# A change to a kernel

A Trainium2 kernel in raw Bass. Each change is traced through the code before it is run; then its result is given, and at the end why.

## The inputs

From the reference program:

~~~python
kernel_name = 'mk_adj_resnorm_d2_adj_256_8a5bd3'
~~~

The reference program's inputs, by name, type and shape:

~~~text
x: float32 [8, 2048, 256]
adj: int32 [2048, 2048]
L0_gnn_Wq: float32 [256, 256]
L0_gnn_bq: float32 [256]
L0_gnn_Wk: float32 [256, 256]
L0_gnn_bk: float32 [256]
L0_gnn_Wv: float32 [256, 256]
L0_gnn_bv: float32 [256]
L0_gnn_Wo: float32 [256, 256]
L0_gnn_bo: float32 [256]
L0_gnn_gamma: float32 [256]
L0_gnn_beta: float32 [256]
L1_gnn_W: float32 [256, 256]
L1_gnn_a: float32 [512, 1]
~~~

## The kernel

This version passes the check below. Parts that the changes do not touch are left out, as marked.

~~~python
from contextlib import ExitStack
import concourse.bass as bass
from concourse import mybir
ALU = mybir.AluOpType
ACT = mybir.ActivationFunctionType
F32 = mybir.dt.float32
F32R = mybir.dt.float32r
BF16 = mybir.dt.bfloat16
I32 = mybir.dt.int32
I8 = mybir.dt.int8
P = 128
HEADS = 4
CLIP = 10.0
EPS = 1e-5
ALPHA = 0.2
BIG = 1.0e38
CW = 512
RING = 8
LAG = 4
SEG = 256
def layer0(nc, x, xT, adjT, wqT, wkT, wvT, woT, bq, bk, bv, bo, gamma, beta, x1):
    B, N, F = x.shape
    KB = F // P
    DH = F // HEADS
    PAIRS = HEADS // 2
    JB = N // P
    NC = N // CW
    T = CW // P
    ROUNDS = NC * PAIRS
# ... lines 30 to 63 stand in the diff
        def sem(name):
            return ctx.enter_context(nc.semaphore(name))
        clip_hi = sb("clip_hi", [P, JB, N], I8)
        x_cols = sb("x_cols", [P, KB, N])
        k_split = sb("k_split", [P, HEADS, N], F32R)
        v_rows = sb("v_rows", [P, JB, F])
        q_hi = sb("q_hi", [P, 2, HEADS, CW], F32R)
        q_lo = sb("q_lo", [P, 2, HEADS, CW], F32R)
        probs = sb("probs", [P, RING, 2, CW])
        psums = sb("psums", [P, 2, 2, CW])
        inv_den = sb("inv_den", [P, 2, CW])
        seg_ctx = sb("seg_ctx", [P, 2, CW])
        ctx_t = sb("ctx_t", [P, 2, PAIRS, CW])
        x_rows = sb("x_rows", [P, 2, T, F])
        res = sb("res", [P, 2, T, F])
        wq = sb("wq", [P, KB, F])
        wk = sb("wk", [P, KB, F])
        wv = sb("wv", [P, KB, F])
        wo = sb("wo", [P, KB, F])
        bq_c = sb("bq_c", [P, PAIRS])
        bk_c = sb("bk_c", [P, PAIRS])
        bv_r = sb("bv_r", [P, F])
        bo_r = sb("bo_r", [P, F])
        gamma_r = sb("gamma_r", [P, F])
        beta_r = sb("beta_r", [P, F])
        ones = sb("ones", [P, HALF])
        bn = sb("bn", [P, 2, T, 6])
# ... lines 91 to 96 left out
        sc_ps = ctx.enter_context(nc.psum_tensor("sc_ps", [P, 2, 2, CW], F32))
        ctx_ps = ctx.enter_context(nc.psum_tensor("ctx_ps", [P, 2, CW], F32))
        den_ps = ctx.enter_context(nc.psum_tensor("den_ps", [P, CW], F32))
        prj_ps = ctx.enter_context(nc.psum_tensor("prj_ps", [P, CW], F32))
        s_w = sem("weights_loaded")
        s_adj = [sem(f"adj_loaded{i}") for i in range(4)]
        s_flag = sem("adj_flagged")
        s_ones = sem("ones_set")
        s_xT = sem("x_cols_loaded")
        s_x = [sem("x_rows_loaded0"), sem("x_rows_loaded1")]
        s_xfree = sem("x_rows_used")
        s_fill = sem("slot_filled")
        s_read = sem("slot_read")
        s_khi = sem("k_hi_ready")
        s_klo = sem("k_lo_ready")
        s_v = sem("v_ready")
        s_prj = sem("prj_filled")
        s_prjfree = sem("prj_read")
        s_qhi = sem("q_hi_ready")
        s_qlo = sem("q_lo_ready")
        s_exp = sem("probs_ready")
        s_pv = sem("context_added")
        s_pool = sem("segment_summed")
        s_den = sem("den_ready")
        s_ln = sem("den_logged")
        s_inv = sem("den_inverted")
        s_norm = sem("segment_normed")
        s_acc = sem("segment_added")
        s_xb = sem("x_plus_bo")
        s_xbeta = sem("x_plus_beta")
        s_bn = [sem("stats_1"), sem("stats_2")]
        s_ag = [sem("mean_var_1"), sem("mean_var_2")]
        s_ve = [sem("var_eps_1"), sem("var_eps_2")]
        s_pw = [sem("rstd_1"), sem("rstd_2")]
        s_rs = [sem("nmr_1"), sem("nmr_2")]
        s_n = [sem("normed_1"), sem("normed_2")]
        s_gam = sem("times_gamma")
        s_z = sem("plus_x")
        s_x1 = [sem("x1_stored0"), sem("x1_stored1")]
        def head_rows(hh):
            return slice(HALF * hh, HALF * hh + HALF)
        stage = probs[:, :, :, :].rearrange("p (s a) h i -> p s (a h i)", s=4).bitcast(I32)
        adj_v = adjT.rearrange("(q a p) (c i) -> c q p a i", p=P, a=4, i=CW)
        block = ctx.enter_context(nc.Block())
        @block.sync
        def _(sp):
            for w, d in ((wk, wkT), (wv, wvT), (wq, wqT), (wo, woT)):
                sp.dma_start(w[:, :, :], d.rearrange("(k p) o -> p k o", p=P)).then_inc(s_w, 16)
            sp.dma_start(x_cols[:, :, :], xT[0].rearrange("(k p) n -> p k n", p=P)).then_inc(s_xT, 16)
            for i in range(NC * 4):
                if i >= 4:
                    sp.wait_ge(s_flag, 2 * (i - 3))
# ... lines 149 to 179 stand in the diff
            pool.memset(minus_half[:, :], -0.5).then_inc(s_ones, 1)
            pool.wait_ge(s_ones, 2)
# ... lines 182 to 219 stand in the diff
                act.dma_start(t[:, :], d.partition_broadcast(P)).then_inc(s_w, 16)
            with nc.allow_non_contiguous_dma(reason="256 biases, once"):
                act.dma_start(bq_c[:, :], bq.rearrange("(k p) -> p k", p=P)).then_inc(s_w, 16)
# ... lines 223 to 275 stand in the diff
                    norm(b, NC - 2, t, 1)
# ... lines 277 to 282 stand in the diff
            pe.sem_inc(s_den, 2)
# ... lines 284 to 381 stand in the diff
            dve.sem_inc(s_prjfree, 1)
            dve.sem_inc(s_norm, 2)
# ... lines 384 to 546 stand in the diff
                offset(b, c - 1, 1)
                add_beta(b, c, 0)
                add_beta(b, c, 1)
# ... lines 550 to 557 stand in the diff
                    times_gamma(b, c, half)
# ... lines 559 to 567 stand in the diff
    JB = N // P
    NC = N // CW
    T = CW // P
    STEPS = NC * JB
    ERING = 8
    AHEAD = 3
    OUT_BANKS = 6
    TU, SU, WU = KB * NC, NC, JB
    USES = TU + SU + WU
    use_at = {u + 2 if u < TU + SU else 14 + (u - TU - SU) * 27 // JB: u for u in range(USES)}
    TAKEN = 4
    assert len(use_at) == USES and max(use_at) + TAKEN < STEPS - AHEAD
    assert NC * T == JB and B % 2 == 0 and B >= 4
    LATE = 3
    def max_at(j):
        return 21 + j * 27 // JB
    ROWS_AT = (53, 55, 57, 59)
    def count(b, per, n=0):
        i, s = b
        return i * (2 * per) + (s * per + n)
    def of_batch(d, b):
        i, s = b
        return d.rearrange("(i s) n f -> i s n f", s=2)[i + s // 2, s % 2]
    def following(b):
        return b[0], b[1] + 1
    def chunk_before(b, c):
        return (b, c - 1) if c else ((b[0], b[1] - 1), NC - 1)
    def run(engine, steps, prologue, tail):
        prologue()
        steps((0, 0), [0], False, True)
        with engine.Fori(0, B // 2 - 1) as i:
# ... lines 599 to 606 left out
    with ExitStack() as ctx:
        def sb(name, shape, dt=F32):
            return ctx.enter_context(nc.sbuf_tensor(name, shape, dt))
        def sem(name):
            return ctx.enter_context(nc.semaphore(name))
        mask = sb("mask", [P, JB, N], BF16)
        x_in = sb("x_in", [P, JB, F])
        x_cols = sb("x1_cols", [P, KB, N])
# ... lines 615 to 631 left out
        bn = sb("bn1", [P, T, 6])
# ... lines 633 to 640 left out
        stage = e[:, :, :].rearrange("p (s a) i -> p s (a i)", s=2).bitcast(I32)
        prep_ps = ctx.enter_context(nc.psum_tensor("prep_ps", [P, 2, CW], F32))
        out_ps = ctx.enter_context(nc.psum_tensor("out_ps", [P, OUT_BANKS, CW], F32))
        s_w = sem("b_weights_loaded")
        s_adj = [sem(f"b_adj_loaded{i}") for i in range(2)]
# ... lines 646 to 649 left out
        s_x = sem("x1_loaded")
# ... lines 651 to 670 left out
        s_bn = sem("b_stats")
        s_ag = sem("b_mean_var")
        s_ve = sem("b_var_eps")
        s_pw = sem("b_rstd")
        s_rs = sem("b_nmr")
# ... lines 676 to 717 left out
            def tail(b):
                store_chunk(b, NC - 1)
                for s in s_st:
                    sp.wait_ge(s, 16 + 16 * B * NC // 2)
# ... lines 722 to 745 left out
            def inverse_deviation(b, c):
                pool.wait_ge(s_ve, count(b, NC, c + 1))
                pool.tensor_tensor(rstd[:, :], var_eps[:, :], minus_half[:, :], ALU.pow).then_inc(s_pw, 1)
            def prologue():
                for j in range(JB):
                    if j % 4 == 0:
                        pool.wait_ge(s_mask, NC * (j // 4 + 1))
                    diag = mask[:, j, j * P:(j + 1) * P]
                    pool.affine_select(out=diag, in_=diag, compare_op=ALU.not_equal, fill=0.0,
                                       base=0, pattern=[[-1, P]], channel_multiplier=1).then_inc(s_diag, 1)
                reduce((0, 0))
# ... lines 757 to 763 left out
            def tail(b):
                residual(b, NC - 1)
                inverse_deviation(b, NC - 1)
# ... lines 767 to 814 left out
            def prologue():
                for u in range(USES):
                    take((0, 0), u)
                for n in range(AHEAD):
                    low_side((0, 0), n)
# ... lines 820 to 839 left out
            def tail(b):
                scale_h(b, NC - 1)
                exp_h(b, NC - 1)
                for t in range(T):
                    norm_h(b, NC - 1, t)
# ... lines 845 to 873 left out
            def prologue():
                for u in range(USES):
                    prepare((0, 0), u)
# ... lines 877 to 952 left out
            def invert(b, c):
                dve.wait_ge(s_mm, count(b, STEPS, ERING + (c + 1) * JB))
                for t in BANK_ORDER:
                    dve.reciprocal(rden[:, c % 2, t:t + 1], out_ps[:, bank(c, t), F:F + 1]).then_inc(s_rd, 1)
# ... lines 957 to 960 left out
            def stats(b, c, t):
                dve.wait_ge(s_r, count(b, NC, c + 1))
                dve.bn_stats(bn[:, t, :], h[:, c % 2, t, :]).then_inc(s_bn, 1)
            def variance(b, c):
                dve.wait_ge(s_bn, count(b, NC * T, T * (c + 1)))
                dve.memset(tick[:, :], 0.0)
                for t in range(T):
                    dve.bn_aggr(mv[:, t, :], bn[:, t, :]).then_inc(s_ag, 1)
                dve.wait_ge(s_ag, count(b, NC * T, T * (c + 1)))
                dve.tensor_scalar(var_eps[:, :], mv[:, :, 1], EPS, None, ALU.add).then_inc(s_ve, 1)
            def offset(b, c):
                dve.wait_ge(s_pw, count(b, NC, c + 1))
                dve.scalar_tensor_tensor(out=nmr[:, :], in0=mv[:, :, 0], scalar=-1.0, in1=rstd[:, :],
                                         op0=ALU.mult, op1=ALU.mult).then_inc(s_rs, 1)
# ... lines 975 to 1030 left out
            def tail(b):
                c = NC - 1
                invert(b, c)
                elu(b, c)
                for t in range(T):
                    stats(b, c, t)
                variance(b, c)
                offset(b, c)
            run(dve, steps, prologue, tail)
def build(nc, x, xT, adjT, wqT, wkT, wvT, woT, bq, bk, bv, bo, gamma, beta, W, a, out):
    x1 = nc.dram_tensor("x1", tuple(x.shape), F32, kind="Internal").ap()
# ... lines 1042 to 1065 left out
~~~

## The check

Each version is built for the chip and then run in the instruction-level simulator with its race detector on. The run must end, and the outputs must be finite and agree with the reference within bounds. A version can fail by a data race, a semaphore race, a deadlock, NaN or inf, wrong values, a read of memory that it has not written, or a refusal by the build. The simulator fills memory that was never written with NaN and refuses most reads of bytes that still belong to an earlier tile. The race detector takes semaphore waits and drains, with what follows from them, as order. Queue order serves between TensorE's matmuls and transposes, except in the row-tile case below; on another engine it does not order a compute instruction's write after an earlier compute instruction's read, whatever the distance. It also counts as data races, when nothing orders them, two engines on one PSUM bank and 32-partition quadrant, reads included; two matmuls from different row tiles of one tiling mode into one bank and quadrant; and two Pool instructions in which different Q7 cores both read or both write the same 16 partitions, the cores being counted from each operand's start partition. A wait on an engine's compute instruction covers its earlier compute instructions. Most reads of SBUF or PSUM bytes last written under another tensor's name are refused, padding included.

## Change 1, to the kernel above

~~~diff
--- before.py
+++ after.py
@@ -30,34 +30,47 @@
     STEPS = ROUNDS * JB
     HALF = P // 2
     LIM = CLIP * DH ** 0.5
-    KU = NC
-    VU = JB // T
-    USES = KU + VU + STEPS
     SJ = SEG // P
     SEGS = STEPS // SJ
     RSEGS = JB // SJ
     D_AT, I_AT, M_AT, A_AT = 5, 5, 7, 3
-    assert SJ == 2
-    PRJ = PAIRS * NC + T * NC
-    q_use, wo_use, count = {}, {}, 0
-    for p in range(PAIRS):
-        q_use[0, p] = count
-        count += 1
-    for c in range(NC):
+    VU = JB // 2
+    V_AHEAD = VU - 3
+    assert SJ == 2 and NC == 4 and JB == 16 and B >= 2
+    uses = {(0, 0): ("v", 5), (0, 1): ("k", 0, 1), (0, 3): ("v", 6), (0, 4): ("k", 1, 1), (0, 6): ("v", 7),
+            (0, 7): ("k", 2, 1), (0, 9): ("k", 3, 1), (1, 0): ("q", 1, 0), (1, 6): ("q", 1, 1)}
+    for c in range(1, NC):
         if c + 1 < NC:
-            q_use[c + 1, 0] = count
-            count += 1
-        if c >= 1:
-            for t in range(T):
-                wo_use[c - 1, t] = count
-                count += 1
-        if c + 1 < NC:
-            q_use[c + 1, 1] = count
-            count += 1
-    for t in range(T):
-        wo_use[NC - 1, t] = count
-        count += 1
-    assert count == PRJ
+            uses.update({(PAIRS * c + p, 0): ("q", c + 1, p) for p in range(PAIRS)})
+    uses.update({(PAIRS * c, 11 + t): ("o", t) for c in range(NC) for t in range(T)})
+    NEXT = {(6, 0): ("q", 0, 0), (6, 6): ("q", 0, 1), (7, 0): ("k", 0, 0), (7, 2): ("k", 1, 0),
+            (7, 4): ("k", 2, 0), (7, 6): ("k", 3, 0), (7, 7): ("v", 0), (7, 9): ("v", 1), (7, 11): ("v", 2),
+            (7, 13): ("v", 3), (7, 15): ("v", 4)}
+    order = sorted([*uses, *NEXT])
+    PRJ = len(order)
+    FIRST = len(NEXT)
+    LAST = B * PRJ
+    def count(b, per, n=0):
+        i, s = b
+        return i * per + (s * per + n)
+    def batch_of(d, b):
+        return d[b[0] + b[1]] if b[1] else d[b[0]]
+    def following(b):
+        return b[0], b[1] + 1
+    def back(b, n, per):
+        return (b, n) if n >= 0 else ((b[0], b[1] - 1), n + per)
+    def use_number(b, at):
+        return count(b, PRJ, FIRST + order.index(at))
+    def run(engine, prologue, chunk, tail):
+        prologue()
+        for c in range(2):
+            chunk((0, 0), c, c, True)
+        with engine.Fori(0, B - 1) as i:
+            for s, c in ((0, 2), (0, 3), (1, 0), (1, 1)):
+                chunk((i, s), c, 2, True)
+        for c in (2, 3):
+            chunk((B - 1, 0), c, 2, False)
+        tail((B - 1, 0))
     with ExitStack() as ctx:
         def sb(name, shape, dt=F32):
             return ctx.enter_context(nc.sbuf_tensor(name, shape, dt))
@@ -149,31 +162,27 @@
                 sp.dma_start(stage[:, i % 4, :].rearrange("p (a i) -> p a i", a=4),
                              adj_v[i // 4, i % 4]).then_inc(s_adj[i % 4], 16)
             def load_rows(b, c):
-                sp.wait_ge(s_xfree, b * NC + c + 1)
-                sp.dma_start(x_rows[:, c % 2, :, :], x[b, c * CW:(c + 1) * CW, :]
+                sp.wait_ge(s_xfree, count(b, NC, c + 1))
+                sp.dma_start(x_rows[:, c % 2, :, :], batch_of(x, b)[c * CW:(c + 1) * CW, :]
                              .rearrange("(t p) f -> p t f", p=P)).then_inc(s_x[c % 2], 16)
             def store_x1(b, c):
-                sp.wait_ge(s_n[1], (b * NC + c) * T + T)
-                sp.dma_start(x1[b, c * CW:(c + 1) * CW, :].rearrange("(t p) f -> p t f", p=P),
+                sp.wait_ge(s_n[1], count(b, NC * T, (c + 1) * T))
+                sp.dma_start(batch_of(x1, b)[c * CW:(c + 1) * CW, :].rearrange("(t p) f -> p t f", p=P),
                              res[:, c % 2, :, :]).then_inc(s_x1[c % 2], 16)
-            def batch(b, last):
-                load_rows(b, 0)
-                load_rows(b, 1)
-                load_rows(b, 2)
-                store_x1(b, 0)
-                load_rows(b, 3)
-                if not last:
-                    sp.wait_ge(s_prj, b * PRJ + q_use[NC - 1, 1] + 1)
-                    sp.dma_start(x_cols[:, :, :], xT[b + 1].rearrange("(k p) n -> p k n", p=P))\
-                      .then_inc(s_xT, 16)
-                store_x1(b, 1)
-                store_x1(b, 2)
-                store_x1(b, 3)
-            with sp.Fori(0, B - 1) as b:
-                batch(b, False)
-            batch(B - 1, True)
-            for s in s_x1:
-                sp.wait_ge(s, 16 + 16 * B * NC // 2)
+            def chunk(b, c, prev, more):
+                load_rows(b, c)
+                if prev == 2:
+                    store_x1(*back(b, c - 2, NC))
+                if c == 2 and more:
+                    sp.wait_ge(s_prj, use_number(b, (5, 0)) + 1)
+                    sp.dma_start(x_cols[:, :, :], batch_of(xT, following(b))
+                                 .rearrange("(k p) n -> p k n", p=P)).then_inc(s_xT, 16)
+            def tail(b):
+                store_x1(b, NC - 2)
+                store_x1(b, NC - 1)
+                for s in s_x1:
+                    sp.wait_ge(s, 16 + 16 * B * NC // 2)
+            run(sp, lambda: None, chunk, tail)
         @block.gpsimd
         def _(pool):
             pool.memset(ones[:, :], 1.0).then_inc(s_ones, 1)
@@ -182,38 +191,40 @@
             pool.sem_inc(s_acc, 2)
             pool.sem_inc(s_pool, RING // SJ)
             def inverse_deviation(b, c, which):
-                pool.wait_ge(s_ve[which], b * NC + c + 1)
+                pool.wait_ge(s_ve[which], count(b, NC, c + 1))
                 pool.tensor_tensor(rstd[:, which, :], var_eps[:, which, :], minus_half[:, :], ALU.pow)\
                     .then_inc(s_pw[which], 1)
             def add_segment(b, q):
                 r, k = divmod(q, RSEGS)
                 c, p = divmod(r, PAIRS)
-                pool.wait_ge(s_norm, 2 + b * SEGS + q + 1)
-                pool.wait_ge(s_acc, 2 + b * SEGS + q)
+                pool.wait_ge(s_norm, count(b, SEGS, 2 + q + 1))
+                pool.wait_ge(s_acc, count(b, SEGS, 2 + q))
                 if k == 0:
                     pool.sem_inc(s_acc, 1)
                     return
                 pool.tensor_tensor(ctx_t[:, c % 2, p, :], ctx_t[:, c % 2, p, :], seg_ctx[:, q % 2, :],
                                    ALU.add).then_inc(s_acc, 1)
-            with pool.Fori(0, B) as b:
-                for q in range(SEGS):
-                    r, k = divmod(q, RSEGS)
-                    c, p = divmod(r, PAIRS)
-                    pool.wait_ge(s_den, b * SEGS + q + 1)
-                    pool.wait_ge(s_exp, b * STEPS + SJ * (q + 1))
-                    pool.tensor_tensor(psums[:, q % 2, :, :], probs[:, (SJ * q) % RING, :, :],
-                                       probs[:, (SJ * q + 1) % RING, :, :], ALU.add).then_inc(s_pool, 1)
-                    if q >= A_AT:
-                        add_segment(b, q - A_AT)
-                    if k == 1 and p == 1 and c >= 1:
-                        inverse_deviation(b, c - 1, 0)
-                    if k == 1 and p == 0 and c >= 2:
-                        inverse_deviation(b, c - 2, 1)
+            def chunk(b, c, prev, more):
+                for p in range(PAIRS):
+                    for k in range(RSEGS):
+                        q = (PAIRS * c + p) * RSEGS + k
+                        pool.wait_ge(s_den, count(b, SEGS, q + 1))
+                        pool.wait_ge(s_exp, count(b, STEPS, SJ * (q + 1)))
+                        pool.tensor_tensor(psums[:, q % 2, :, :], probs[:, (SJ * q) % RING, :, :],
+                                           probs[:, (SJ * q + 1) % RING, :, :], ALU.add).then_inc(s_pool, 1)
+                        if prev or q >= A_AT:
+                            add_segment(*back(b, q - A_AT, SEGS))
+                        if k == 1 and p == 1 and prev:
+                            inverse_deviation(*back(b, c - 1, NC), 0)
+                        if k == 1 and p == 0 and prev == 2:
+                            inverse_deviation(*back(b, c - 2, NC), 1)
+            def tail(b):
                 inverse_deviation(b, NC - 2, 1)
                 for q in range(SEGS - A_AT, SEGS):
                     add_segment(b, q)
                 inverse_deviation(b, NC - 1, 0)
                 inverse_deviation(b, NC - 1, 1)
+            run(pool, lambda: None, chunk, tail)
         @block.scalar
         def _(act):
             for t, d in ((bv_r, bv), (bo_r, bo), (gamma_r, gamma), (beta_r, beta)):
@@ -223,53 +234,66 @@
                 act.dma_start(bk_c[:, :], bk.rearrange("(k p) -> p k", p=P)).then_inc(s_w, 16)
             act.preload_act_table_set("natural_log_exp_and_others")
             act.wait_ge(s_w, 160)
-            def split_q_hi(b, c, p, k):
+            def k_hi(c, p):
+                for hh in range(2):
+                    r = head_rows(hh)
+                    act.activation(k_split[r, 2 * p + hh, c * CW:(c + 1) * CW], prj_ps[r, :], ACT.Identity,
+                                   bias=bk_c[r, p:p + 1]).then_inc(s_khi, 1)
+            def q_hi_part(c, p, k):
                 hh, d = ((0, 0), (0, 1), (1, 1), (1, 0))[k]
-                if k == 0:
-                    act.wait_ge(s_prj, b * PRJ + q_use[c, p] + 1)
                 r = head_rows(hh)
                 act.activation(q_hi[head_rows(d), c % 2, 2 * p + hh, :], prj_ps[r, :], ACT.Identity,
                                bias=bq_c[r, p:p + 1]).then_inc(s_qhi, 1)
             def norm(b, c, t, which):
                 if t == 0:
-                    act.wait_ge(s_rs[which], b * NC + c + 1)
+                    act.wait_ge(s_rs[which], count(b, NC, c + 1))
                     if which == 1:
-                        act.wait_ge(s_z, 2 * (b * NC + c) + 2)
+                        act.wait_ge(s_z, count(b, 2 * NC, 2 * c + 2))
                 act.activation(res[:, c % 2, t, :], res[:, c % 2, t, :], ACT.Identity,
                                scale=rstd[:, which, t:t + 1], bias=nmr[:, which, t:t + 1])\
                    .then_inc(s_n[which], 1)
             def invert(b, q):
-                act.wait_ge(s_den, 2 + b * SEGS + q + 1)
-                act.wait_ge(s_norm, b * SEGS + q + 1)
+                act.wait_ge(s_den, count(b, SEGS, 2 + q + 1))
+                act.wait_ge(s_norm, count(b, SEGS, q + 1))
                 act.activation(inv_den[:, q % 2, :], den_ps[:, :], ACT.Ln).then_inc(s_ln, 1)
-                act.wait_ge(s_ln, 1 + b * SEGS + q + 1)
+                act.wait_ge(s_ln, count(b, SEGS, 1 + q + 1))
                 act.activation(inv_den[:, q % 2, :], inv_den[:, q % 2, :], ACT.Exp, scale=-1.0)\
                    .then_inc(s_inv, 1)
-            with act.Fori(0, B) as b:
-                for c in range(NC):
-                    u = c
-                    act.wait_ge(s_fill, b * USES + u + 1)
-                    for h in range(HEADS):
-                        r = head_rows(h % 2)
-                        act.activation(k_split[r, h, c * CW:(c + 1) * CW], sc_ps[r, u % 2, h // 2, :],
-                                       ACT.Identity, bias=bk_c[r, h // 2:h // 2 + 1]).then_inc(s_khi, 1)
-                for p in range(PAIRS):
-                    for k in range(4):
-                        split_q_hi(b, 0, p, k)
-                for n in range(STEPS):
-                    r, j = divmod(n, JB)
-                    c, p = divmod(r, PAIRS)
-                    act.wait_ge(s_read, 2 + b * USES + KU + VU + n + 1)
-                    act.activation(probs[:, n % RING, :, :], probs[:, n % RING, :, :], ACT.Exp,
-                                   scale=DH ** -0.5).then_inc(s_exp, 1)
-                    if n >= I_AT and (n - I_AT) % SJ == 0:
-                        invert(b, (n - I_AT) // SJ)
-                    if c + 1 < NC and j <= 3:
-                        split_q_hi(b, c + 1, p, j)
-                    if c >= 1 and p == 1 and j in (4, 5, 7, 8):
-                        norm(b, c - 1, (4, 5, 7, 8).index(j), 0)
-                    if c >= 2 and p == 0 and j in (4, 5, 7, 8):
-                        norm(b, c - 2, (4, 5, 7, 8).index(j), 1)
+            def prologue():
+                for u, at in enumerate(NEXT):
+                    kind, *which = NEXT[at]
+                    act.wait_ge(s_prj, u + 1)
+                    if kind == "k":
+                        k_hi(*which)
+                    if kind == "q":
+                        for k in range(4):
+                            q_hi_part(*which, k)
+            def chunk(b, c, prev, more):
+                for r in (PAIRS * c, PAIRS * c + 1):
+                    for j in range(JB):
+                        p, n = r % PAIRS, r * JB + j
+                        act.wait_ge(s_read, count(b, STEPS, 2 + n + 1))
+                        act.activation(probs[:, n % RING, :, :], probs[:, n % RING, :, :], ACT.Exp,
+                                       scale=DH ** -0.5).then_inc(s_exp, 1)
+                        if (prev or n >= I_AT) and (n - I_AT) % SJ == 0:
+                            at, m = back(b, n - I_AT, STEPS)
+                            invert(at, m // SJ)
+                        for later in range(2):
+                            at = (r, j - later)
+                            if at in uses or more and at in NEXT:
+                                kind, *which = uses[at] if at in uses else NEXT[at]
+                                if kind in "kq" and later == 0:
+                                    act.wait_ge(s_prj, use_number(b, at) + 1)
+                                if kind == "k" and later == 0:
+                                    k_hi(*which)
+                                if kind == "q":
+                                    q_hi_part(*which, 2 * later)
+                                    q_hi_part(*which, 2 * later + 1)
+                        if prev and p == 1 and j in (4, 5, 7, 8):
+                            norm(*back(b, c - 1, NC), (4, 5, 7, 8).index(j), 0)
+                        if prev == 2 and p == 0 and j in (4, 5, 7, 8):
+                            norm(*back(b, c - 2, NC), (4, 5, 7, 8).index(j), 1)
+            def tail(b):
                 for q in range((STEPS - I_AT + 1) // SJ, SEGS):
                     invert(b, q)
                 for t in range(T):
@@ -277,6 +301,7 @@
                 for which in range(2):
                     for t in range(T):
                         norm(b, NC - 1, t, which)
+            run(act, prologue, chunk, tail)
         @block.tensor
         def _(pe):
             pe.sem_inc(s_pv, RING)
@@ -284,98 +309,107 @@
             pe.sem_inc(s_ln, 1)
             pe.wait_ge(s_w, 160)
             pe.wait_ge(s_ones, 1)
-            def project_q(b, c, p):
-                u = q_use[c, p]
-                pe.wait_ge(s_prjfree, b * PRJ + u + 1)
-                for k in range(KB):
-                    last = pe.matmul(prj_ps[:, :], wq[:, k, p * P:(p + 1) * P],
-                                     x_cols[:, k, c * CW:(c + 1) * CW], start=(k == 0), stop=(k == KB - 1))
-                last.then_inc(s_prj, 1)
-            def project_out(b, c, t):
-                u = wo_use[c, t]
-                pe.wait_ge(s_prjfree, b * PRJ + u + 1)
-                if t == 0:
-                    pe.wait_ge(s_acc, 2 + b * SEGS + PAIRS * RSEGS * (c + 1))
-                for k in range(KB):
-                    last = pe.matmul(prj_ps[:, 0:F], ctx_t[:, c % 2, k, t * P:(t + 1) * P], wo[:, k, :],
-                                     start=(k == 0), stop=(k == KB - 1))
+            def project(b, kind, which, number):
+                pe.wait_ge(s_prjfree, number + 1)
+                if kind == "k":
+                    c, p = which
+                    for k in range(KB):
+                        last = pe.matmul(prj_ps[:, :], wk[:, k, p * P:(p + 1) * P],
+                                         x_cols[:, k, c * CW:(c + 1) * CW], start=(k == 0), stop=(k == KB - 1))
+                if kind == "q":
+                    c, p = which
+                    for k in range(KB):
+                        last = pe.matmul(prj_ps[:, :], wq[:, k, p * P:(p + 1) * P],
+                                         x_cols[:, k, c * CW:(c + 1) * CW], start=(k == 0), stop=(k == KB - 1))
+                if kind == "v":
+                    g, = which
+                    for t in range(2):
+                        for k in range(KB):
+                            last = pe.matmul(prj_ps[:, t * F:(t + 1) * F],
+                                             x_cols[:, k, (2 * g + t) * P:(2 * g + t + 1) * P], wv[:, k, :],
+                                             start=(k == 0), stop=(k == KB - 1))
+                if kind == "o":
+                    (at, c), t = b, which[0]
+                    if t == 0:
+                        pe.wait_ge(s_acc, count(at, SEGS, 2 + PAIRS * RSEGS * (c + 1)))
+                    for k in range(KB):
+                        last = pe.matmul(prj_ps[:, 0:F], ctx_t[:, c % 2, k, t * P:(t + 1) * P], wo[:, k, :],
+                                         start=(k == 0), stop=(k == KB - 1))
                 last.then_inc(s_prj, 1)
             def scores(b, n):
                 r, j = divmod(n, JB)
                 c, p = divmod(r, PAIRS)
-                u = KU + VU + n
                 if j == 0:
-                    pe.wait_ge(s_qlo, b * 8 * NC + 8 * c + 4 * (p + 1))
-                    pe.wait_ge(s_qhi, b * 8 * NC + 8 * c + 4 * (p + 1))
-                pe.wait_ge(s_read, b * USES + u + 1)
+                    pe.wait_ge(s_qlo, count(b, 8 * NC, 8 * c + 4 * (p + 1)))
+                    pe.wait_ge(s_qhi, count(b, 8 * NC, 8 * c + 4 * (p + 1)))
+                    if c == 0:
+                        pe.wait_ge(s_khi, count(b, 4 * NC, 2 * NC * (p + 1)))
+                        pe.wait_ge(s_klo, count(b, 4 * NC, 2 * NC * (p + 1)))
+                pe.wait_ge(s_read, count(b, STEPS, n + 1))
                 for hh in range(2):
                     h = 2 * p + hh
                     lhs = k_split[:, h, j * P:(j + 1) * P]
-                    pe.matmul(sc_ps[:, u % 2, hh, :], lhs, q_hi[:, c % 2, h, :], start=True, stop=False)
-                    last = pe.matmul(sc_ps[:, u % 2, hh, :], lhs, q_lo[:, c % 2, h, :],
+                    pe.matmul(sc_ps[:, n % 2, hh, :], lhs, q_hi[:, c % 2, h, :], start=True, stop=False)
+                    last = pe.matmul(sc_ps[:, n % 2, hh, :], lhs, q_lo[:, c % 2, h, :],
                                      start=False, stop=True)
                 last.then_inc(s_fill, 1)
             def context(b, n):
                 r, j = divmod(n, JB)
                 p, q = r % PAIRS, n // SJ
+                if r == 0 and j % 2 == 0:
+                    pe.wait_ge(s_v, count(b, VU, j // 2 + 1))
                 if n % SJ == 0:
-                    pe.wait_ge(s_norm, b * SEGS + q + 1)
-                pe.wait_ge(s_exp, b * STEPS + n + 1)
+                    pe.wait_ge(s_norm, count(b, SEGS, q + 1))
+                pe.wait_ge(s_exp, count(b, STEPS, n + 1))
                 for hh in range(2):
                     h = 2 * p + hh
                     last = pe.matmul(ctx_ps[head_rows(hh), q % 2, :], v_rows[:, j, h * DH:(h + 1) * DH],
                                      probs[:, n % RING, hh, :], start=(n % SJ == 0), stop=(n % SJ == SJ - 1))
                 last.then_inc(s_pv, 1)
             def denominator(b, q):
-                pe.wait_ge(s_pool, RING // SJ + b * SEGS + q + 1)
-                pe.wait_ge(s_ln, b * SEGS + q + 1)
+                pe.wait_ge(s_pool, count(b, SEGS, RING // SJ + q + 1))
+                pe.wait_ge(s_ln, count(b, SEGS, q + 1))
                 for hh in range(2):
                     last = pe.matmul(den_ps[head_rows(hh), :], ones[:, :], psums[:, q % 2, hh, :],
                                      start=True, stop=True)
                 last.then_inc(s_den, 1)
-            with pe.Fori(0, B) as b:
-                pe.wait_ge(s_xT, 16 * b + 16)
-                for c in range(NC):
-                    u = c
-                    pe.wait_ge(s_read, b * USES + u + 1)
-                    for p in range(PAIRS):
-                        for k in range(KB):
-                            last = pe.matmul(sc_ps[:, u % 2, p, :], wk[:, k, p * P:(p + 1) * P],
-                                             x_cols[:, k, c * CW:(c + 1) * CW],
-                                             start=(k == 0), stop=(k == KB - 1))
-                    last.then_inc(s_fill, 1)
-                for g in range(VU):
-                    u = KU + g
-                    pe.wait_ge(s_read, b * USES + u + 1)
-                    v_ps = sc_ps[:, u % 2, :, :].rearrange("p h (t f) -> p (h t) f", f=F)
-                    for t in range(T):
-                        for k in range(KB):
-                            last = pe.matmul(v_ps[:, t, :], x_cols[:, k, (g * T + t) * P:(g * T + t + 1) * P],
-                                             wv[:, k, :], start=(k == 0), stop=(k == KB - 1))
-                    last.then_inc(s_fill, 1)
-                for p in range(PAIRS):
-                    project_q(b, 0, p)
-                pe.wait_ge(s_khi, 4 * NC * (b + 1))
-                pe.wait_ge(s_klo, 4 * NC * (b + 1))
-                pe.wait_ge(s_v, VU * (b + 1))
-                for n in range(STEPS):
-                    r, j = divmod(n, JB)
-                    c, p = divmod(r, PAIRS)
-                    scores(b, n)
-                    if n >= LAG:
-                        context(b, n - LAG)
-                    if c + 1 < NC and j == 0:
-                        project_q(b, c + 1, p)
-                    if n >= D_AT and (n - D_AT) % SJ == 0:
-                        denominator(b, (n - D_AT) // SJ)
-                    if c >= 1 and p == 0 and 11 <= j <= 14:
-                        project_out(b, c - 1, j - 11)
+            def prologue():
+                pe.wait_ge(s_xT, 16)
+                for u, at in enumerate(NEXT):
+                    kind, *which = NEXT[at]
+                    project(None, kind, which, u)
+            def chunk(b, c, prev, more):
+                for r in (PAIRS * c, PAIRS * c + 1):
+                    for j in range(JB):
+                        n = r * JB + j
+                        scores(b, n)
+                        if prev or n >= LAG:
+                            context(*back(b, n - LAG, STEPS))
+                        if (prev or n >= D_AT) and (n - D_AT) % SJ == 0:
+                            at, m = back(b, n - D_AT, STEPS)
+                            denominator(at, m // SJ)
+                        at = (r, j)
+                        if at in NEXT and more:
+                            kind, *which = NEXT[at]
+                            if at == (6, 0):
+                                pe.wait_ge(s_xT, count(b, 16, 32))
+                            project(b, kind, which, use_number(b, at))
+                        if at in uses:
+                            kind, *which = uses[at]
+                            if kind != "o":
+                                project(b, kind, which, use_number(b, at))
+                            elif prev:
+                                project(back(b, c - 1, NC), kind, which, use_number(b, at))
+                            elif which[0] == 0:
+                                pe.sem_inc(s_prj, T)
+            def tail(b):
                 for n in range(STEPS - LAG, STEPS):
                     context(b, n)
                 for q in range((STEPS - D_AT + 1) // SJ, SEGS):
                     denominator(b, q)
                 for t in range(T):
-                    project_out(b, NC - 1, t)
+                    project((b, NC - 1), "o", (t,), LAST + t)
+            run(pe, prologue, chunk, tail)
         @block.vector
         def _(dve):
             dve.sem_inc(s_read, 2)
@@ -384,163 +418,169 @@
             dve.sem_inc(s_xfree, 2)
             for s in s_x1:
                 dve.sem_inc(s, 16)
-            for i in range(NC * 4):
-                c, q = divmod(i, 4)
-                dve.wait_ge(s_adj[i % 4], 16 * (i // 4 + 1))
-                piece = stage[:, i % 4, :]
-                dve.tensor_scalar(piece, piece, 0, int(2 * LIM), ALU.not_equal, ALU.mult).then_inc(s_flag, 1)
-                dve.wait_ge(s_flag, 2 * i + 1)
-                dve.tensor_scalar(clip_hi[:, 4 * q:4 * q + 4, c * CW:(c + 1) * CW],
-                                  piece.rearrange("p (a i) -> p a i", a=4), -LIM, None, ALU.add)\
-                   .then_inc(s_flag, 1)
-            dve.wait_ge(s_flag, 2 * NC * 4)
-            dve.wait_ge(s_w, 160)
-            def split_q_lo(b, c, p, k):
+            def k_lo(b, c, p):
+                dve.wait_ge(s_khi, count(b, 4 * NC, 2 * NC * p + 2 * (c + 1)))
+                for hh in range(2):
+                    r, o, h = head_rows(hh), head_rows(1 - hh), 2 * p + hh
+                    dve.scalar_tensor_tensor(
+                        out=k_split[o, h, c * CW:(c + 1) * CW], in0=prj_ps[r, :], scalar=bk_c[r, p:p + 1],
+                        in1=k_split[r, h, c * CW:(c + 1) * CW].bitcast(F32),
+                        op0=ALU.add, op1=ALU.subtract).then_inc(s_klo, 1)
+                dve.wait_ge(s_klo, count(b, 4 * NC, 2 * NC * p + 2 * (c + 1)))
+                dve.sem_inc(s_prjfree, 1)
+            def q_lo_part(b, c, p, k):
                 hh, d = ((0, 0), (0, 1), (1, 1), (1, 0))[k]
                 r = head_rows(hh)
                 if k == 0:
-                    dve.wait_ge(s_qhi, b * 8 * NC + 8 * c + 4 * (p + 1))
+                    dve.wait_ge(s_qhi, count(b, 8 * NC, 8 * c + 4 * (p + 1)))
                 dve.scalar_tensor_tensor(out=q_lo[head_rows(d), c % 2, 2 * p + hh, :], in0=prj_ps[r, :],
                                          scalar=bq_c[r, p:p + 1],
                                          in1=q_hi[r, c % 2, 2 * p + hh, :].bitcast(F32),
                                          op0=ALU.add, op1=ALU.subtract).then_inc(s_qlo, 1)
                 if k == 3:
-                    dve.wait_ge(s_qlo, b * 8 * NC + 8 * c + 4 * (p + 1))
+                    dve.wait_ge(s_qlo, count(b, 8 * NC, 8 * c + 4 * (p + 1)))
                     dve.sem_inc(s_prjfree, 1)
+            def take_v(b, g, number):
+                dve.wait_ge(s_prj, number + 1)
+                dve.tensor_tensor(v_rows[:, 2 * g:2 * g + 2, :],
+                                  prj_ps[:, :].rearrange("p (t f) -> p t f", f=F),
+                                  bv_r[:, None, :].broadcast_to([P, 2, F]), ALU.add).then_inc(s_v, 1)
+                dve.wait_ge(s_v, count(b, VU, g + 1))
+                dve.sem_inc(s_prjfree, 1)
             def normalise(b, q):
                 r, k = divmod(q, RSEGS)
                 c, p = divmod(r, PAIRS)
-                dve.wait_ge(s_inv, b * SEGS + q + 1)
-                dve.wait_ge(s_pv, RING + b * STEPS + SJ * (q + 1))
+                dve.wait_ge(s_inv, count(b, SEGS, q + 1))
+                dve.wait_ge(s_pv, count(b, STEPS, RING + SJ * (q + 1)))
                 if k == 0:
                     to = ctx_t[:, c % 2, p, :]
                 else:
-                    dve.wait_ge(s_acc, b * SEGS + q + 1)
+                    dve.wait_ge(s_acc, count(b, SEGS, q + 1))
                     to = seg_ctx[:, q % 2, :]
                 dve.tensor_tensor(to, ctx_ps[:, q % 2, :], inv_den[:, q % 2, :], ALU.mult).then_inc(s_norm, 1)
             def add_bo(b, c, half):
-                g = b * NC + c
                 two = slice(2 * half, 2 * half + 2)
                 if half == 0:
-                    dve.wait_ge(s_x[c % 2], 16 * (b * (NC // 2) + c // 2 + 1))
-                    dve.wait_ge(s_x1[c % 2], 16 * (b * (NC // 2) + c // 2 + 1))
+                    dve.wait_ge(s_x[c % 2], count(b, 16 * (NC // 2), 16 * (c // 2 + 1)))
+                    dve.wait_ge(s_x1[c % 2], count(b, 16 * (NC // 2), 16 * (c // 2 + 1)))
                 dve.tensor_tensor(res[:, c % 2, two, :], x_rows[:, c % 2, two, :],
                                   bo_r[:, None, :].broadcast_to([P, 2, F]), ALU.add).then_inc(s_xb, 1)
             def add_beta(b, c, half):
-                g = b * NC + c
                 two = slice(2 * half, 2 * half + 2)
-                dve.wait_ge(s_xb, 2 * g + 2)
+                dve.wait_ge(s_xb, count(b, 2 * NC, 2 * c + 2))
                 dve.tensor_tensor(x_rows[:, c % 2, two, :], x_rows[:, c % 2, two, :],
                                   beta_r[:, None, :].broadcast_to([P, 2, F]), ALU.add).then_inc(s_xbeta, 1)
-            def add_projection(b, c, t):
-                u = b * PRJ + wo_use[c, t]
-                dve.wait_ge(s_prj, u + 1)
-                dve.wait_ge(s_xb, 2 * (b * NC + c) + 2)
+            def add_projection(b, c, t, number):
+                dve.wait_ge(s_prj, number + 1)
+                dve.wait_ge(s_xb, count(b, 2 * NC, 2 * c + 2))
                 dve.tensor_tensor(res[:, c % 2, t, :], prj_ps[:, 0:F], res[:, c % 2, t, :], ALU.add)\
                    .then_inc(s_prjfree, 1)
-            def stats(b, c, t, which):
-                g = b * NC + c
-                if which == 0:
-                    dve.wait_ge(s_prjfree, 1 + b * PRJ + wo_use[c, t] + 1)
-                else:
-                    dve.wait_ge(s_z, 2 * g + 1 + t // 2)
-                dve.bn_stats(bn[:, which, t, :], res[:, c % 2, t, :]).then_inc(s_bn[which], 1)
-            def aggregate(b, c, which):
-                dve.wait_ge(s_bn[which], T * (b * NC + c + 1))
+                dve.wait_ge(s_prjfree, 1 + number + 1)
+                dve.bn_stats(bn[:, 0, t, :], res[:, c % 2, t, :]).then_inc(s_bn[0], 1)
+            def stats(b, c, t):
+                dve.wait_ge(s_z, count(b, 2 * NC, 2 * c + 1 + t // 2))
+                dve.bn_stats(bn[:, 1, t, :], res[:, c % 2, t, :]).then_inc(s_bn[1], 1)
+            def variance(b, c, which):
+                dve.wait_ge(s_bn[which], count(b, NC * T, T * (c + 1)))
                 dve.memset(tick[:, :], 0.0)
                 for t in range(T):
                     dve.bn_aggr(mv[:, which, t, :], bn[:, which, t, :]).then_inc(s_ag[which], 1)
-            def variance(b, c, which):
-                g = b * NC + c
-                aggregate(b, c, which)
-                dve.wait_ge(s_ag[which], T * g + T)
+                dve.wait_ge(s_ag[which], count(b, NC * T, T * (c + 1)))
                 dve.tensor_scalar(var_eps[:, which, :], mv[:, which, :, 1], EPS, None, ALU.add)\
                    .then_inc(s_ve[which], 1)
             def offset(b, c, which):
-                dve.wait_ge(s_pw[which], b * NC + c + 1)
+                dve.wait_ge(s_pw[which], count(b, NC, c + 1))
                 dve.scalar_tensor_tensor(out=nmr[:, which, :], in0=mv[:, which, :, 0], scalar=-1.0,
                                          in1=rstd[:, which, :], op0=ALU.mult, op1=ALU.mult)\
                    .then_inc(s_rs[which], 1)
             def times_gamma(b, c, half):
-                g = b * NC + c
                 two = slice(2 * half, 2 * half + 2)
-                dve.wait_ge(s_n[0], T * g + 2 * (half + 1))
+                dve.wait_ge(s_n[0], count(b, NC * T, T * c + 2 * (half + 1)))
                 dve.tensor_tensor(res[:, c % 2, two, :], res[:, c % 2, two, :],
                                   gamma_r[:, None, :].broadcast_to([P, 2, F]), ALU.mult).then_inc(s_gam, 1)
             def add_x(b, c, half):
-                g = b * NC + c
                 two = slice(2 * half, 2 * half + 2)
-                dve.wait_ge(s_gam, 2 * g + 1 + half)
-                dve.wait_ge(s_xbeta, 2 * g + 1 + half)
+                dve.wait_ge(s_gam, count(b, 2 * NC, 2 * c + 1 + half))
+                dve.wait_ge(s_xbeta, count(b, 2 * NC, 2 * c + 1 + half))
                 dve.tensor_tensor(res[:, c % 2, two, :], res[:, c % 2, two, :],
                                   x_rows[:, c % 2, two, :], ALU.add).then_inc(s_z, 1)
                 if half == 1:
-                    dve.wait_ge(s_z, 2 * g + 2)
+                    dve.wait_ge(s_z, count(b, 2 * NC, 2 * c + 2))
                     dve.sem_inc(s_xfree, 1)
-            with dve.Fori(0, B) as b:
-                for c in range(NC):
-                    u = c
-                    for h in range(HEADS):
-                        r, o = head_rows(h % 2), head_rows(1 - h % 2)
-                        dve.wait_ge(s_khi, b * 4 * NC + 4 * c + h + 1)
+            def prologue():
+                dve.wait_ge(s_w, 160)
+                for u, at in enumerate(NEXT):
+                    kind, *which = NEXT[at]
+                    if kind == "k":
+                        k_lo((0, 0), *which)
+                    if kind == "q":
+                        for k in range(4):
+                            q_lo_part((0, 0), *which, k)
+                    if kind == "v":
+                        take_v((0, 0), *which, u)
+                for i in range(NC * 4):
+                    c, q = divmod(i, 4)
+                    dve.wait_ge(s_adj[i % 4], 16 * (i // 4 + 1))
+                    piece = stage[:, i % 4, :]
+                    dve.tensor_scalar(piece, piece, 0, int(2 * LIM), ALU.not_equal, ALU.mult).then_inc(s_flag, 1)
+                    dve.wait_ge(s_flag, 2 * i + 1)
+                    dve.tensor_scalar(clip_hi[:, 4 * q:4 * q + 4, c * CW:(c + 1) * CW],
+                                      piece.rearrange("p (a i) -> p a i", a=4), -LIM, None, ALU.add)\
+                       .then_inc(s_flag, 1)
+                dve.wait_ge(s_flag, 2 * NC * 4)
+            def chunk(b, c, prev, more):
+                for r in (PAIRS * c, PAIRS * c + 1):
+                    for j in range(JB):
+                        p, n = r % PAIRS, r * JB + j
+                        dve.wait_ge(s_fill, count(b, STEPS, n + 1))
+                        dve.wait_ge(s_pv, count(b, STEPS, n + 1))
+                        if n % SJ == 0:
+                            dve.wait_ge(s_pool, count(b, SEGS, n // SJ + 1))
                         dve.scalar_tensor_tensor(
-                            out=k_split[o, h, c * CW:(c + 1) * CW], in0=sc_ps[r, u % 2, h // 2, :],
-                            scalar=bk_c[r, h // 2:h // 2 + 1],
-                            in1=k_split[r, h, c * CW:(c + 1) * CW].bitcast(F32),
-                            op0=ALU.add, op1=ALU.subtract).then_inc(s_klo, 1)
-                    dve.wait_ge(s_klo, b * 4 * NC + 4 * c + 4)
-                    dve.sem_inc(s_read, 1)
-                for g in range(VU):
-                    u = KU + g
-                    dve.wait_ge(s_fill, b * USES + u + 1)
-                    dve.tensor_tensor(v_rows[:, T * g:T * g + T, :],
-                                      sc_ps[:, u % 2, :, :].rearrange("p h (t f) -> p (h t) f", f=F),
-                                      bv_r[:, None, :].broadcast_to([P, T, F]), ALU.add).then_inc(s_v, 1)
-                    dve.wait_ge(s_v, b * VU + g + 1)
-                    dve.sem_inc(s_read, 1)
-                for p in range(PAIRS):
-                    for k in range(4):
-                        split_q_lo(b, 0, p, k)
-                for n in range(STEPS):
-                    r, j = divmod(n, JB)
-                    c, p = divmod(r, PAIRS)
-                    u = KU + VU + n
-                    dve.wait_ge(s_fill, b * USES + u + 1)
-                    dve.wait_ge(s_pv, b * STEPS + n + 1)
-                    if n % SJ == 0:
-                        dve.wait_ge(s_pool, b * SEGS + n // SJ + 1)
-                    dve.scalar_tensor_tensor(
-                        out=probs[:, n % RING, :, :], in0=sc_ps[:, u % 2, :, :], scalar=-LIM,
-                        in1=clip_hi[:, j, c * CW:(c + 1) * CW][:, None, :].broadcast_to([P, 2, CW]),
-                        op0=ALU.max, op1=ALU.min).then_inc(s_read, 1)
-                    if n >= M_AT and (n - M_AT) % SJ == 0:
-                        normalise(b, (n - M_AT) // SJ)
-                    if c + 1 < NC and j in (4, 5):
-                        split_q_lo(b, c + 1, p, 2 * (j - 4))
-                        split_q_lo(b, c + 1, p, 2 * (j - 4) + 1)
-                    if c >= 1 and p == 0:
-                        if j in (0, 1):
-                            add_bo(b, c - 1, j)
-                        if j == 3 and c >= 2:
-                            offset(b, c - 2, 1)
-                        if 12 <= j <= 15:
-                            add_projection(b, c - 1, j - 12)
-                            stats(b, c - 1, j - 12, 0)
-                        if j == 15:
-                            variance(b, c - 1, 0)
-                    if c >= 1 and p == 1:
-                        if j in (0, 1):
-                            add_beta(b, c - 1, j)
-                        if j == 3:
-                            offset(b, c - 1, 0)
-                        if j in (12, 13):
-                            times_gamma(b, c - 1, j - 12)
-                        if j in (13, 14):
-                            add_x(b, c - 1, j - 13)
-                        if j == 15:
-                            for t in range(T):
-                                stats(b, c - 1, t, 1)
-                            variance(b, c - 1, 1)
+                            out=probs[:, n % RING, :, :], in0=sc_ps[:, n % 2, :, :], scalar=-LIM,
+                            in1=clip_hi[:, j, c * CW:(c + 1) * CW][:, None, :].broadcast_to([P, 2, CW]),
+                            op0=ALU.max, op1=ALU.min).then_inc(s_read, 1)
+                        if (prev or n >= M_AT) and (n - M_AT) % SJ == 0:
+                            at, m = back(b, n - M_AT, STEPS)
+                            normalise(at, m // SJ)
+                        for later in range(4):
+                            at = (r, j - later)
+                            if at in uses or more and at in NEXT:
+                                kind, *which = uses[at] if at in uses else NEXT[at]
+                                of = b if at in uses and uses[at][0] in "kvq" else following(b)
+                                if kind == "v" and later == 0:
+                                    take_v(of, *which, use_number(b, at))
+                                if kind == "k" and later == 1:
+                                    k_lo(of, *which)
+                                if kind == "q" and later >= 2:
+                                    q_lo_part(of, *which, 2 * (later - 2))
+                                    q_lo_part(of, *which, 2 * (later - 2) + 1)
+                        before = back(b, c - 1, NC)
+                        if prev and p == 0:
+                            if j in (0, 1):
+                                add_bo(*before, j)
+                            if j == 3 and prev == 2:
+                                offset(*back(b, c - 2, NC), 1)
+                            if 12 <= j <= 15:
+                                add_projection(*before, j - 12, use_number(b, (r, j - 1)))
+                            if j == 15:
+                                variance(*before, 0)
+                        if not prev and (r, j) == (0, 12):
+                            dve.sem_inc(s_prjfree, T)
+                        if prev and p == 1:
+                            if j in (0, 1):
+                                add_beta(*before, j)
+                            if j == 3:
+                                offset(*before, 0)
+                            if j in (12, 13):
+                                times_gamma(*before, j - 12)
+                            if j in (13, 14):
+                                add_x(*before, j - 13)
+                            if j == 15:
+                                for t in range(T):
+                                    stats(*before, t)
+                                variance(*before, 1)
+            def tail(b):
                 c = NC - 1
                 add_bo(b, c, 0)
                 add_bo(b, c, 1)
@@ -550,8 +590,7 @@
                 for q in range((STEPS - M_AT + 1) // SJ, SEGS):
                     normalise(b, q)
                 for t in range(T):
-                    add_projection(b, c, t)
-                    stats(b, c, t, 0)
+                    add_projection(b, c, t, LAST + t)
                 variance(b, c, 0)
                 offset(b, c, 0)
                 for half in range(2):
@@ -559,9 +598,10 @@
                 for half in range(2):
                     add_x(b, c, half)
                 for t in range(T):
-                    stats(b, c, t, 1)
+                    stats(b, c, t)
                 variance(b, c, 1)
                 offset(b, c, 1)
+            run(dve, prologue, chunk, tail)
 def layer1(nc, x1, adjT, W, a, out):
     B, N, F = x1.shape
     KB = F // P
~~~

### Trace

1. Hunks in diff order.
 - Constants: the tables `KU`, `USES`, `q_use` and `wo_use` give way to `uses`, `NEXT`, `order`, `PRJ`, `FIRST`, `LAST`. Helpers `count`, `back` and `use_number` are new, and so is `run`, which splits the batches as chunks 0,1 / Fori(2,3,0',1') / 2,3 / tail.
 - SP: loads of `x_rows` and `x_cols` and stores of `res`, per chunk.
 - Pool: segment sums per chunk, counts rewritten.
 - ACT: k, q parts now come from the single bank `prj_ps`.
 - PE: one `project` for k, q, v, o; new waits on `s_khi`, `s_klo`, `s_v`; new `pe.sem_inc(s_prj, T)`.
 - DVE: `k_lo`, `q_lo_part`, `take_v`; the adjacency staging moves after the first projections; new `dve.sem_inc(s_prjfree, T)`.

2. Shapes. `F // P` is the KB of the code and T=4, JB=16, NC=4 follow from the assert. PAIRS=2, so rounds r run 0..7, STEPS=128, SEGS=64, RSEGS=8, VU=8. `uses` has 9 literal entries, 4 q entries at (2,0),(3,0),(4,0),(5,0), and 16 "o" entries at j=11..14 of r=0,2,4,6: 29. `NEXT` has 11. No key is shared. PRJ=40, FIRST=11, LAST=40B.

3. First trips of `prj_ps`. `s_prjfree` starts at 1. Prologue use u waits u+1, and DVE raises the count once per use (`k_lo`, `q_lo_part` with k==3, `take_v`), giving 12 after 11 uses. The first in-loop use is (0,0): index 0, number 11, wait 12. Met. (0,9) is index 6, number 17, wait 18: 1+11+6=18. Met. Then the absent "o" uses of chunk 0 are covered by `pe.sem_inc(s_prj, T)` and DVE's `dve.sem_inc(s_prjfree, T)`. (1,0) is index 11, wait 23: 1+11+7+4=23. Met.

4. Does `pe.sem_inc(s_prj, T)` at (0,11) run ahead of the k matmul of (0,9)? ACT waits `s_prj` ≥ 18 for that matmul. PE passes `scores` 10 and 11, whose `s_read` waits cover DVE only through step 9; `s_fill` 10 covers scores 9, which was issued before the k projection. No printed wait orders the projection's completion before the increment. The Trainium skill's PSUM page says a sequencer increment can fire while a matmul is in flight. If 17 + 4 = 21 arrived first, ACT would read early. In time there are two full steps between, so this is possible rather than certain; whether the detector objects is left open.

5. Overwrites across batches. Next k pair 0 at (7,0) writes heads 0,1, last read by scores (6,15). ACT's exp of step (7,0) waits `s_read`, hence `s_fill` of (7,0), which covers earlier PE work. `v` group 0 at (7,7) writes blocks 0,1; `take_v` waits `s_prj` on a matmul issued after context (7,3). Group 4 at (7,15) writes blocks 8,9 after context (7,11). Group 5 at (0,0) writes 10,11 after context (7,12). Group 6 at (0,3) writes 12,13 after context (7,15). All are covered by a wait on a later PE instruction.

6. q slots. q(0,·) at (6,0),(6,6) writes slot 0 while r=6,7 read slot 1. q(1,·) at (1,0),(1,6) writes slot 1 while r=0,1 read slot 0. Consumers wait `count(b, 8 * NC, 8 * c + 4 * (p + 1))`, which matches the production order.

7. `x_cols` reload. SP waits `use_number(b, (5, 0)) + 1`, the last current-batch reader, and PE waits `s_xT` ≥ 16b+32 before (6,0). The prologue load gives 16 and the first reload 32. The order holds. `load_rows` of chunk g waits for g+1 on `s_xfree`, which starts at 2: two slots, correct.

8. The middle trip of the numbering, with `more` True. At (6,11), the indices before it are 9 + 4 + 12 = 25 from `uses`, plus (6,0) and (6,6) from `NEXT`: index 27. Number is 40b+38, wait 40b+39. Raised so far: 1+11+40b+27 = 40b+39. Met.

9. The last batch, `chunk((0-based B - 1, 0), 3, 2, False)`. Is the numbering still right with `more` False? PE issues `NEXT` only under `if at in NEXT and more`, so (6,0) and (6,6) are skipped. DVE's condition `at in uses or more and at in NEXT` skips them too. Nothing adds to `s_prj` or `s_prjfree` in their place; the T increments are confined to `not prev`, chunk 0. At (6,11) `use_number` still returns 40(B-1)+11+27, so PE runs `pe.wait_ge(s_prjfree, number + 1)` for 40(B-1)+39. The count is 1 + 11 + 40(B-1) + 25 = 40(B-1)+37, short by 2.

10. Could a later DVE action supply the two? DVE at (6,12) calls `add_projection` with `dve.wait_ge(s_prj, number + 1)` on PE's use (6,11), which PE never issues. Its own `s_prjfree` increment stands behind that wait. PE is stuck before scores (6,12), so DVE stops even earlier, at `s_fill` for that step. ACT and Pool then run dry. SP waits on `s_n[1]`. No engine can advance.

11. Tail check. LAST=40B needs `s_prjfree` ≥ 40B+1, and 1+11+40(B-1)+29 = 40B+1. So the tail counts the skipped `NEXT` uses as absent while (6,11)..(6,14) count two of them as present; the two conventions disagree only there.

12. PSUM in `take_v`: two 256-column halves of one bank. The second `start=True` clears bits, not data, and the first half's group is already complete, so its values stand.

13. Weighing. The stall of step 9 holds for every schedule and every B ≥ 2: PE waits for a count two above all that can be raised. The unordered increment of step 4 is met earlier but depends on timing or on the detector's strictness. The forecast is a deadlock in the last batch at round 6, step 11.

Verdict before the run: it deadlocks (chance of passing: 3 in 100).

### Result

The version failed with a semaphore race.

~~~text
SemaphoreRace: PE (I-3296) increments semaphore 116:prj_filled from 18 to 22 and is not ordered after Activation (I-1350)'s wait for it >= 18, which can be met by PE (I-3273) (incremented it to 18) and also by this update: on hardware the wait may pass after either.
~~~

## Trying a fix

Step 4 found it: the message's 18 to 22 is `pe.sem_inc(s_prj, T)`, and Activation's wait for 18 belongs to the k use at (0, 9). A PE wait for `s_prj` 18 supplies the missing order. Step 9's shortage and a hidden take order at (7, 7) are mended too.

~~~diff
--- before.py
+++ after.py
@@ -60,6 +60,7 @@
     def back(b, n, per):
         return (b, n) if n >= 0 else ((b[0], b[1] - 1), n + per)
-    def use_number(b, at):
-        return count(b, PRJ, FIRST + order.index(at))
+    def use_number(b, at, more=True):
+        issued = [o for o in order if more or o not in NEXT]
+        return count(b, PRJ, FIRST + issued.index(at))
     def run(engine, prologue, chunk, tail):
         prologue()
@@ -400,6 +401,7 @@
                                 project(b, kind, which, use_number(b, at))
                             elif prev:
-                                project(back(b, c - 1, NC), kind, which, use_number(b, at))
+                                project(back(b, c - 1, NC), kind, which, use_number(b, at, more))
                             elif which[0] == 0:
+                                pe.wait_ge(s_prj, use_number(b, at))
                                 pe.sem_inc(s_prj, T)
             def tail(b):
@@ -544,5 +546,5 @@
                             at, m = back(b, n - M_AT, STEPS)
                             normalise(at, m // SJ)
-                        for later in range(4):
+                        for later in range(3, -1, -1):
                             at = (r, j - later)
                             if at in uses or more and at in NEXT:
@@ -563,5 +565,5 @@
                                 offset(*back(b, c - 2, NC), 1)
                             if 12 <= j <= 15:
-                                add_projection(*before, j - 12, use_number(b, (r, j - 1)))
+                                add_projection(*before, j - 12, use_number(b, (r, j - 1), more))
                             if j == 15:
                                 variance(*before, 0)
~~~

Index 7 gives the new wait 18, so the increment follows every counted matmul. Dropping `NEXT` when `more` is false makes (6, 11) wait for 40(B-1)+37, exactly the supply. At (7, 7) DVE would call `take_v` before the `k_lo` of (7, 6) that frees `prj_ps`; descending `later` reverses that. No storage is added. A further hidden order fault remains the risk. Chance of passing: 77 in 100.

The patched version passed the check.

The run confirms that the four hunks together pass; no hunk was tested alone, and the patched version was not run on a chip. The wait cures the reported fault, since PE adds its four only after the counted projection has finished. It gives up one overlap: PE holds at (0, 11) until that projection is complete. The numbering and take-order hunks rest on arithmetic.

## Why change 1 failed

A bare increment that could meet a wait for an earlier update must be ordered after that wait, or after the increments that the wait counted. The message asks for the first, and the second is safe too. Before the change every increment of `s_prj` rode on a matmul and absent uses had no number, so no bare increment could overtake a projection.

Two more rules apply, neither shown by a run. A use number may count only uses that are issued or whose increments are made up for, as chunk 0 does with its two increments of `T`. And where uses share the one bank `prj_ps`, an engine must free an earlier use before it waits for a later one.

A chip could be harmed (not run). By the Trainium skill's PSUM page a sequencer increment can fire while a matmul is in flight, so 17 + 4 = 21 could release ACT onto an unfinished `prj_ps`.

The trace in hindsight. Step 4 found the right pair and the missing order, then left the detector's answer open. Step 13 ranked it second as something that "depends on timing". The check lists a semaphore race as a failure and asks for order, so timing does not excuse it, and it is met in the first chunk.

The stall of steps 9 and 10 recounts correctly (37 against 39), though no run showed it. The patched version removes it by leaving `NEXT` out of the numbering when `more` is false.

No step visited an earlier stall. Step 5 checked (7, 7) only for overwrites. In `for later in range(4)`, DVE at j = 7 calls `take_v` for (7, 7) before `k_lo` for (7, 6). In batch 0, PE's projection needs `s_prjfree` at 47, but only 46 is raised until that `k_lo` runs, while `take_v` waits for `s_prj` at 47. This deadlock, also not shown by a run, precedes the last batch, so step 13's forecast of a deadlock at round 6 of the last batch named a place that the version could not have reached. The patched version iterates `range(3, -1, -1)`.

To carry over. When a skipped use is replaced by a bare semaphore increment, check every wait on another engine that it could satisfy: the increment must be ordered after that wait or after the increments that the wait counted. Such an unordered pair is reported as a semaphore race however far apart the two are in time.
